# Finer block interleave in the node-side phases (normalise, transpose, product, bias, store) across the Vector, Scalar and Tensor engines

A Trainium2 kernel in raw Bass, reviewed for correctness before it was run.

## The reference

~~~python
import numpy as np
import jax
import jax.numpy as jnp
def _softmax(x, axis=-1):
    return jax.nn.softmax(x, axis=axis)
def _gelu(x):
    return jax.nn.gelu(x, approximate=True)
def _silu(x):
    return jax.nn.silu(x)
def _sigmoid(x):
    return jax.nn.sigmoid(x)
def _layernorm(x, axis=-1, eps=1e-05):
    m = jnp.mean(x, axis=axis, keepdims=True)
    v = jnp.var(x, axis=axis, keepdims=True)
    return (x - m) / jnp.sqrt(v + eps)
def _scatter_add(tgt, idx, src, axis=0):
    return tgt.at[idx].add(src)
def _segment_sum(src, seg, n):
    return jax.ops.segment_sum(src, seg, n)
kernel_name = 'mk_gnn_resnorm_d4_gnn_r8_55eafd'
def setup_inputs(seed: int=0):
    np.random.seed(seed)
    _w = jnp.asarray
    def _rec_inputs():
        import jax
        import jax.numpy as jnp
        _gk = jax.random.key(seed)
        x = -0.0003713 + 1 * jax.random.normal(jax.random.fold_in(_gk, 1), (6250, 256), jnp.float32)
        src = jax.random.randint(jax.random.fold_in(_gk, 2), (100000,), 0, 6250, jnp.int32)
        dst = jax.random.randint(jax.random.fold_in(_gk, 3), (100000,), 0, 6250, jnp.int32)
        _o = jnp.argsort(dst, stable=True)
        src = src[_o]
        dst = dst[_o]
        edge_attr_64 = 0.000312547 + 1.00004 * jax.random.normal(jax.random.fold_in(_gk, 12), (100000, 64), jnp.float32)
        edge_type_16 = jax.random.randint(jax.random.fold_in(_gk, 14), (100000,), 0, 16, jnp.int32)
        edge_weight1 = jax.random.uniform(jax.random.fold_in(_gk, 15), (100000, 1), jnp.float32, 0.0, 1)
        return (x, src, dst, edge_attr_64, edge_type_16, edge_weight1)
    x, src, dst, edge_attr_64, edge_type_16, edge_weight1 = _rec_inputs()
    def _L0_gnn_setup():
        import jax, jax.numpy as jnp
        import numpy as np
        N_NODES = 6250
        N_EDGES = 100000
        NUM_RELS = 16
        FEAT = 256
        OUT = 256
        key = jax.random.key(seed)
        ks = jax.random.split(key, 7)
        h = jax.random.normal(ks[0], (N_NODES, FEAT), dtype=jnp.float32)
        norm = jax.random.uniform(ks[1], (N_EDGES, 1), dtype=jnp.float32)
        weight = jax.random.normal(ks[2], (NUM_RELS, FEAT, OUT), dtype=jnp.float32) * 0.05
        gate_weight = jax.random.normal(ks[3], (NUM_RELS, FEAT, 1), dtype=jnp.float32) * 0.05
        src = jax.random.randint(ks[4], (N_EDGES,), 0, N_NODES)
        dst = jax.random.randint(ks[5], (N_EDGES,), 0, N_NODES)
        rel_type = jax.random.randint(ks[6], (N_EDGES,), 0, NUM_RELS)
        return {'h': h, 'norm': norm, 'weight': weight, 'gate_weight': gate_weight, 'src': src, 'dst': dst, 'rel_type': rel_type}
    _L0_gnn_all = _L0_gnn_setup()
    _L0_gnn_in = {k: v for k, v in _L0_gnn_all.items() if k in ('weight', 'gate_weight')}
    del _L0_gnn_all
    def _L1_gnn_setup():
        import jax, jax.numpy as jnp
        import numpy as np
        N_NODES = 12500
        N_EDGES = 200000
        D_IN = 256
        D_OUT = 256
        key = jax.random.key(seed)
        k1, k2, k3, k4 = jax.random.split(key, 4)
        x = jax.random.normal(k1, (N_NODES, D_IN), dtype=jnp.float32)
        edge_index = jax.random.randint(k2, (2, N_EDGES), 0, N_NODES, dtype=jnp.int64)
        W = jax.random.normal(k3, (D_OUT, D_IN), dtype=jnp.float32) * (1.0 / np.sqrt(D_IN))
        b = jax.random.normal(k4, (D_OUT,), dtype=jnp.float32) * 0.01
        return {'x': x, 'edge_index': edge_index, 'W': W, 'b': b}
    _L1_gnn_all = _L1_gnn_setup()
    _L1_gnn_in = {k: v for k, v in _L1_gnn_all.items() if k in ('W', 'b')}
    del _L1_gnn_all
    def _L2_gnn_setup():
        import jax, jax.numpy as jnp
        import numpy as np
        N, E, H, DE = (1250, 31250, 256, 64)
        EPS = 1e-05
        def _lin_init(k, fan_in, shape):
            s = 1.0 / np.sqrt(fan_in)
            return jax.random.uniform(k, shape, jnp.float32, -s, s)
        key = jax.random.key(seed)
        ks = jax.random.split(key, 12)
        x = jax.random.normal(ks[0], (N, H), jnp.float32)
        edge_index = jax.random.randint(ks[1], (2, E), 0, N)
        edge_attr = jax.random.normal(ks[2], (E, DE), jnp.float32)
        d_in = H + DE
        W1 = _lin_init(ks[3], d_in, (d_in, H))
        b1 = _lin_init(ks[4], d_in, (H,))
        W2 = _lin_init(ks[5], H, (H, H))
        b2 = _lin_init(ks[6], H, (H,))
        Wg = _lin_init(ks[7], d_in, (d_in, H))
        bg = _lin_init(ks[8], d_in, (H,))
        gamma = jnp.ones((H,), jnp.float32)
        beta = jnp.zeros((H,), jnp.float32)
        return {'x': x, 'edge_index': edge_index, 'edge_attr': edge_attr, 'W1': W1, 'b1': b1, 'W2': W2, 'b2': b2, 'Wg': Wg, 'bg': bg, 'gamma': gamma, 'beta': beta}
    _L2_gnn_all = _L2_gnn_setup()
    _L2_gnn_in = {k: v for k, v in _L2_gnn_all.items() if k in ('W1', 'b1', 'W2', 'b2', 'Wg', 'bg', 'gamma', 'beta')}
    del _L2_gnn_all
    def _L3_gnn_setup():
        import jax, jax.numpy as jnp
        import numpy as np
        N = 6250
        E = 200000
        D = 256
        H = 256
        EPS = 1e-05
        def _gnn_layer(x, row, col, W, b, g, beta):
            n = x.shape[0]
            neigh = x[col]
            agg = jax.ops.segment_sum(neigh, row, num_segments=n)
            deg = jax.ops.segment_sum(jnp.ones((row.shape[0],), x.dtype), row, num_segments=n)
            deg = jnp.maximum(deg, 1.0)[:, None]
            h = (x + agg / deg) @ W.T + b
            mu = jnp.mean(h, axis=-1, keepdims=True)
            var = jnp.mean(jnp.square(h - mu), axis=-1, keepdims=True)
            hn = (h - mu) * jax.lax.rsqrt(var + EPS) * g + beta
            return jax.nn.silu(hn)
        key = jax.random.key(seed)
        ks = jax.random.split(key, 12)
        x = jax.random.normal(ks[0], (N, D), dtype=jnp.float32)
        edge_index = jax.random.randint(ks[1], (2, E), 0, N, dtype=jnp.int32)
        s0 = 1.0 / np.sqrt(D)
        s1 = 1.0 / np.sqrt(H)
        W0 = jax.random.uniform(ks[2], (H, D), jnp.float32, -s0, s0)
        b0 = jax.random.uniform(ks[3], (H,), jnp.float32, -s0, s0)
        g0 = jnp.ones((H,), jnp.float32)
        beta0 = jnp.zeros((H,), jnp.float32)
        W1 = jax.random.uniform(ks[4], (H, H), jnp.float32, -s1, s1)
        b1 = jax.random.uniform(ks[5], (H,), jnp.float32, -s1, s1)
        g1 = jnp.ones((H,), jnp.float32)
        beta1 = jnp.zeros((H,), jnp.float32)
        return {'x': x, 'edge_index': edge_index, 'W0': W0, 'b0': b0, 'g0': g0, 'beta0': beta0, 'W1': W1, 'b1': b1, 'g1': g1, 'beta1': beta1}
    _L3_gnn_all = _L3_gnn_setup()
    _L3_gnn_in = {k: v for k, v in _L3_gnn_all.items() if k in ('W0', 'b0', 'g0', 'beta0', 'W1', 'b1', 'g1', 'beta1')}
    del _L3_gnn_all
    return {'x': x, 'src': src, 'dst': dst, 'edge_attr_64': edge_attr_64, 'edge_type_16': edge_type_16, 'edge_weight1': edge_weight1, 'L0_gnn_weight': _L0_gnn_in['weight'], 'L0_gnn_gate_weight': _L0_gnn_in['gate_weight'], 'L1_gnn_W': _L1_gnn_in['W'], 'L1_gnn_b': _L1_gnn_in['b'], 'L2_gnn_W1': _L2_gnn_in['W1'], 'L2_gnn_b1': _L2_gnn_in['b1'], 'L2_gnn_W2': _L2_gnn_in['W2'], 'L2_gnn_b2': _L2_gnn_in['b2'], 'L2_gnn_Wg': _L2_gnn_in['Wg'], 'L2_gnn_bg': _L2_gnn_in['bg'], 'L2_gnn_gamma': _L2_gnn_in['gamma'], 'L2_gnn_beta': _L2_gnn_in['beta'], 'L3_gnn_W0': _L3_gnn_in['W0'], 'L3_gnn_b0': _L3_gnn_in['b0'], 'L3_gnn_g0': _L3_gnn_in['g0'], 'L3_gnn_beta0': _L3_gnn_in['beta0'], 'L3_gnn_W1': _L3_gnn_in['W1'], 'L3_gnn_b1': _L3_gnn_in['b1'], 'L3_gnn_g1': _L3_gnn_in['g1'], 'L3_gnn_beta1': _L3_gnn_in['beta1']}
def reference(x, src, dst, edge_attr_64, edge_type_16, edge_weight1, L0_gnn_weight, L0_gnn_gate_weight, L1_gnn_W, L1_gnn_b, L2_gnn_W1, L2_gnn_b1, L2_gnn_W2, L2_gnn_b2, L2_gnn_Wg, L2_gnn_bg, L2_gnn_gamma, L2_gnn_beta, L3_gnn_W0, L3_gnn_b0, L3_gnn_g0, L3_gnn_beta0, L3_gnn_W1, L3_gnn_b1, L3_gnn_g1, L3_gnn_beta1):
    import jax
    import jax.numpy as jnp
    def _L0_gnn_ref(h, norm, weight, gate_weight, src, dst, rel_type):
        import jax, jax.numpy as jnp
        import numpy as np
        N_NODES = 6250
        N_EDGES = 100000
        NUM_RELS = 16
        FEAT = 256
        OUT = 256
        n_nodes = h.shape[0]
        all_msg = jnp.einsum('nf,rfo->rno', h, weight)
        msg = all_msg[rel_type, src] * norm
        all_gate = jnp.einsum('nf,rf->rn', h, gate_weight[..., 0])
        gate = jax.nn.sigmoid(all_gate[rel_type, src])[:, None]
        msg = msg * gate
        agg = jax.ops.segment_sum(msg, dst, num_segments=n_nodes)
        return jax.nn.relu(agg)
    def _L1_gnn_ref(x, edge_index, W, b):
        import jax, jax.numpy as jnp
        import numpy as np
        N_NODES = 12500
        N_EDGES = 200000
        D_IN = 256
        D_OUT = 256
        h = jnp.einsum('nd,od->no', x, W) + b
        row, col = (edge_index[0], edge_index[1])
        msgs = h[col]
        out = jax.ops.segment_sum(msgs, row, num_segments=h.shape[0])
        return out
    def _L2_gnn_ref(x, edge_index, edge_attr, W1, b1, W2, b2, Wg, bg, gamma, beta):
        import jax, jax.numpy as jnp
        import numpy as np
        N, E, H, DE = (1250, 31250, 256, 64)
        EPS = 1e-05
        def _lin_init(k, fan_in, shape):
            s = 1.0 / np.sqrt(fan_in)
            return jax.random.uniform(k, shape, jnp.float32, -s, s)
        src, dst = (edge_index[0], edge_index[1])
        ei = jnp.concatenate([x[src], edge_attr], axis=-1)
        core = jnp.maximum(ei @ W1 + b1, 0.0) @ W2 + b2
        gate = jax.nn.sigmoid(ei @ Wg + bg)
        msg = gate * core
        agg = jax.ops.segment_sum(msg, dst, num_segments=x.shape[0])
        out = agg + x
        mu = jnp.mean(out, axis=-1, keepdims=True)
        var = jnp.var(out, axis=-1, keepdims=True)
        out = (out - mu) * jax.lax.rsqrt(var + EPS) * gamma + beta
        return out
    def _L3_gnn_ref(x, edge_index, W0, b0, g0, beta0, W1, b1, g1, beta1):
        import jax, jax.numpy as jnp
        import numpy as np
        N = 6250
        E = 200000
        D = 256
        H = 256
        EPS = 1e-05
        def _gnn_layer(x, row, col, W, b, g, beta):
            n = x.shape[0]
            neigh = x[col]
            agg = jax.ops.segment_sum(neigh, row, num_segments=n)
            deg = jax.ops.segment_sum(jnp.ones((row.shape[0],), x.dtype), row, num_segments=n)
            deg = jnp.maximum(deg, 1.0)[:, None]
            h = (x + agg / deg) @ W.T + b
            mu = jnp.mean(h, axis=-1, keepdims=True)
            var = jnp.mean(jnp.square(h - mu), axis=-1, keepdims=True)
            hn = (h - mu) * jax.lax.rsqrt(var + EPS) * g + beta
            return jax.nn.silu(hn)
        row, col = (edge_index[0], edge_index[1])
        x = _gnn_layer(x, row, col, W0, b0, g0, beta0)
        x = _gnn_layer(x, row, col, W1, b1, g1, beta1)
        return x
    edge_index = jnp.stack([src, dst])
    x = _layernorm(x + _L0_gnn_ref(x, edge_weight1, L0_gnn_weight, L0_gnn_gate_weight, src, dst, edge_type_16), axis=-1)
    x = _layernorm(x + _L1_gnn_ref(x, edge_index, L1_gnn_W, L1_gnn_b), axis=-1)
    x = _layernorm(x + _L2_gnn_ref(x, edge_index, edge_attr_64, L2_gnn_W1, L2_gnn_b1, L2_gnn_W2, L2_gnn_b2, L2_gnn_Wg, L2_gnn_bg, L2_gnn_gamma, L2_gnn_beta), axis=-1)
    x = _layernorm(x + _L3_gnn_ref(x, edge_index, L3_gnn_W0, L3_gnn_b0, L3_gnn_g0, L3_gnn_beta0, L3_gnn_W1, L3_gnn_b1, L3_gnn_g1, L3_gnn_beta1), axis=-1)
    return x
_drawn_inputs = setup_inputs
def setup_inputs(seed=0):
    import zlib
    import numpy as np
    out = dict(_drawn_inputs(seed))
    spreads = {'L2_gnn_gamma': (1.0, 0.2),
     'L2_gnn_beta': (0.0, 0.1),
     'L3_gnn_g0': (1.0, 0.2),
     'L3_gnn_beta0': (0.0, 0.1),
     'L3_gnn_g1': (1.0, 0.2),
     'L3_gnn_beta1': (0.0, 0.1)}
    factors = {'L2_gnn_bg': 6.641}
    for name, (base, spread) in spreads.items():
        noise = np.random.default_rng([zlib.crc32(name.encode()), seed]).standard_normal(out[name].shape)
        drawn = base * np.exp(spread * noise) if base else spread * noise
        out[name] = jnp.asarray(drawn.astype(out[name].dtype))
    for name, factor in factors.items():
        out[name] = (out[name] * factor).astype(out[name].dtype)
    return out
~~~

## The kernel before

This version passed the check below.

Parts that the change does not touch are left out, as marked.

~~~python
from contextlib import ExitStack
import concourse.bass as bass
from concourse import mybir
ALU = mybir.AluOpType
ACT = mybir.ActivationFunctionType
F32 = mybir.dt.float32
I32 = mybir.dt.int32
R32 = mybir.dt.float32r
P = 128
N, D = 6250, 256
E, DE, R = 100000, 64, 16
KC = D // P
NB = 50
FULL = N // P
TAIL = N - FULL * P
EPP = 125
EPT = E // EPP
USED = FULL + 1
TILES = 832
SLOTS = TILES * P
U = 8
BODY = 2 * U
CH = 4
RING = BODY // CH
TURNS = TILES // BODY
SC = 16
SCHUNKS = EPT // SC
MORE_BLOCKS = 9
SPLIT = (0, 4, 19, 22, SCHUNKS // 2)
RW = 6
SW = 3
NI = 5
MS = 4
SUM_LAG = 4
LOW_LAG = 4
LATE = 12
AW = D + 1
EPS = 1e-5
TB = 7
assert NB % NI == 0 and NB % 2 == 0
assert TILES * P >= E + USED * (P - 1) and TILES % BODY == 0 and EPT % (2 * SC) == 0
class Chain:
# ... lines 43 to 49 left out
    def wait_for(self, k):
        self.eng.wait_ge(self.sem, self.base + k)
    def enter(self, i, per):
        self.outer, self.per = self.base + self.n, per
        self.base, self.n = self.outer + i * per, 0
    def leave(self, turns):
        assert self.n == self.per, (self.n, self.per)
        self.base, self.n = self.outer + turns * self.per, 0
def program(nc, x, src, dst, edge_attr, edge_type, edge_weight, w_rel, w_gate, w_l1, b_l1,
            w1, b1, w2, b2, wg, bg, gamma, beta, w_a, b_a, g_a, be_a, w_b, b_b, g_b, be_b, out):
    ctx = ExitStack()
    with ctx:
        def sb(name, shape, dt=F32):
            return ctx.enter_context(nc.sbuf_tensor(name, shape, dt))
        def sem(name):
            return ctx.enter_context(nc.semaphore(name))
        t_rel = nc.dram_tensor("t_rel", (NB * P * R, D), F32).ap()
        t_h = nc.dram_tensor("t_h", (NB * P, D), F32).ap()
        t_pg = nc.dram_tensor("t_pg", (NB * P, 2 * D), F32).ap()
        t_x3 = nc.dram_tensor("t_x3", (NB * P, D), F32).ap()
        t_y1 = nc.dram_tensor("t_y1", (NB * P, D), F32).ap()
        r_dst = nc.dram_tensor("r_dst", (SLOTS, RW), I32).ap()
        r_src = nc.dram_tensor("r_src", (SLOTS, SW), I32).ap()
        d_tb = nc.dram_tensor("d_tb", (3, TB * P), I32).ap()
        d_tf = nc.dram_tensor("d_tf", (1, TB * P), F32).ap()
        X = sb("X", [P, NB, D])
# ... lines 76 to 84 left out
        G = arena[:, :].rearrange("p (s n) -> p s n", s=U)
# ... lines 86 to 144 left out
        ps = [ctx.enter_context(nc.psum_tensor(f"ps{i}", [P, 512], F32)) for i in range(8)]
# ... lines 146 to 182 left out
        HALF = {0: 0, 1: 1, 2: 0, 3: 1, 4: 1}
        VIEW = [r_dst.rearrange("(p t) w -> p (t w)", p=P), r_src.rearrange("(p t) w -> p (t w)", p=P)]
        WORDS = [RW, SW]
        PER = [16 * CH if HALF[L] == 0 else 16 for L in range(5)]
        BEFORE = [TURNS * sum(PER[:L]) for L in range(5)]
        def X_(b):
            return X[:, bass.ds(b, 1), :].rearrange("p a w -> p (a w)")
        def X5(b):
            return X[:, bass.ds(b, NI), :]
        def acc5(b):
            return acc[:, bass.ds(b, NI), 0:D]
        def acc_(b, w=D):
            return acc[:, bass.ds(b, 1), 0:w].rearrange("p a w -> p (a w)")
        @block.sync
        def _(sp):
# ... lines 198 to 265 left out
            first_regs = [sp.alloc_register(f"first{j}") for j in range(BODY)]
            def record_chunks(L, features=False):
                k = HALF[L]
                w = CH * WORDS[k]
# ... lines 270 to 287 left out
            def store_blocks(L, table, buf, ready, credits):
                with sp.Fori(0, NB // 2) as c:
                    for par in range(2):
                        sp.wait_ge(ready, c * 2 + par + (1 + credits))
                        sp.dma_start(table[bass.ds((c * 2 + par) * P, P), :], buf[par])\
                          .then_inc(n[L][f"sto{par}"], 16)
            def store_from_X(L, table, m, ready, credits):
                rows_of = table.rearrange("(b p) f -> p b f", p=P)
                with sp.Fori(0, NB // m) as c:
                    sp.wait_ge(ready, c * m + (m + credits))
                    sp.dma_start(rows_of[:, bass.ds(c * m, m), :], X[:, bass.ds(c * m, m), :]).then_inc(n[L]["sto0"], 16)
            sp.wait_ge(prefilled, 16 * 8)
            scatter_chunks(1, 0, SPLIT[1])
# ... lines 301 to 328 left out
            record_chunks(4)
            sp.wait_ge(n[4]["mm"], NB + 2)
            with sp.Fori(0, NB // 2) as c:
                for par in range(2):
                    sp.wait_ge(x3_used, c * 2 + par + 1)
                    sp.dma_start(xs[:, par, :], t_x3[bass.ds((c * 2 + par) * P, P), :]).then_inc(x3_in[par], 16)
            rows_of = out[0:FULL * P, :].rearrange("(b p) f -> p b f", p=P)
            with sp.Fori(0, FULL // NI) as c:
                sp.wait_ge(out_ready, c * NI + NI)
                sp.dma_start(rows_of[:, bass.ds(c * NI, NI), :], X[:, bass.ds(c * NI, NI), :]).then_inc(n[4]["sto0"], 16)
            sp.wait_ge(out_ready, USED)
            o = FULL // NI * NI
# ... lines 341 to 344 left out
        def _(pool):
# ... lines 346 to 351 left out
            pool.iota(lane[:, :], [[1, P]], base=0, channel_multiplier=0,
                      allow_small_or_imprecise_dtypes=True).then_inc(consts, 1)
            pool.iota(tcol[:, :], [[1, TB]], base=0, channel_multiplier=TB,
                      allow_small_or_imprecise_dtypes=True).then_inc(consts, 1)
            pool.iota(recd[:, :, 4], [[1, EPT]], base=0, channel_multiplier=EPT).then_inc(consts, 1)
            pool.memset(recd[:, :, RW - 1], 0).then_inc(consts, 1)
# ... lines 358 to 374 left out
            def scatter(k, a, b):
                rw = WORDS[k]
                with pool.Fori(a, b) as c:
                    for par in range(2):
                        pool.wait_ge(scat_in[k][par], c * 16 + 16)
                        pool.sem_inc(went_on, 1)
                        for j in range(SC):
                            r = scat[:, par, j * rw:(j + 1) * rw]
                            pool.indirect_dma_start(out=(r_dst, r_src)[k], in_=r, in_offset=None,
                                                    out_offset=bass.IndirectOffsetOnAxis(ap=r[:, rw - 1:rw], axis=0))\
                                .then_inc(scattered[k][par], 16)
            def gather(L, table, column, width, features=False):
                rw = WORDS[HALF[L]]
                def turn(c, first=False):
                    for j in range(BODY):
                        q_, s, r = j // CH, j % U, rec[:, j * rw:(j + 1) * rw]
# ... lines 391 to 426 left out
            def stored(L):
                for k in ("sto0", "sto1") if L < 2 else ("sto0",):
                    pool.wait_ge(n[L][k], 16 * (NB // (2 if L < 2 else NI)) + 16)
            for par in range(2):
                pool.wait_ge(q[f"st{par}"], 16 * NB + 16)
            gather(0, t_rel, 0, D)
            scatter(1, SPLIT[2], SPLIT[3])
# ... lines 434 to 456 left out
        def _(dve):
            ch = Chain(dve, v_sem)
            V = nc.vector
# ... lines 460 to 593 left out
            def make_hot(L, T, j, c):
# ... lines 595 to 610 left out
                else:
                    V.tensor_scalar(onehot[:, s, :], lane[:, :], node, None, ALU.is_equal).then_inc(hot[L], 1)
            def add_tile(L, T, j, width, bank):
                b = dve.snap(blk_regs[j], min_val=0, max_val=USED - 1)
                dve.wait_ge(summed[L], T + 1)
                dve.wait_ge(done[L], T + BODY)
                a = acc_(b, width)
                V.tensor_tensor(a, a, bank[:, 0:width], ALU.add).then_inc(done[L], 1)
            def edge_adds(L, width):
                dve.wait_ge(acc_clear, L + 1)
                dve.wait_ge(tb_back, 64)
                LAG = 3
# ... lines 623 to 640 left out
            def gate_sum(c, jj):
                T, o = c * BODY + jj, jj % 2
                dve.wait_ge(e["gp"], T + 3)
                dve.wait_ge(e["sig"], T + 1)
                V.tensor_tensor(gs[:, o, :], ps[3 + o][:, 0:D], G[:, jj % U, D:2 * D], ALU.add).then_inc(e["gs"], 1)
            def message(c, jj):
                T, o = c * BODY + jj, jj % 2
                dve.wait_ge(e["sig"], T + 3)
                dve.wait_ge(e["core"], T + 3)
                dve.wait_ge(e["ml"], T + 1)
                V.tensor_tensor(msg[:, jj % MS, :], ps[5 + o][:, 0:D], sg[:, o, :], ALU.mult).then_inc(e["msg"], 1)
            def edge2_turn(c, first=False, last=False):
                if first:
                    load_blocks(0, c)
                for j in range(BODY):
                    if j == SUM_LAG and not first:
                        load_blocks(0, c)
                    make_hot(2, c * BODY + j, j, c)
                    if not (last and j == BODY - 1):
                        attr_low(c, j + 1)
                    hidden_low(c, j)
                    gate_sum(c, j)
                    if not first or j >= 1:
                        message(c, j - 1)
                    if not first or j >= SUM_LAG:
                        add_tile(2, c * BODY + (j - SUM_LAG), (j - SUM_LAG) % BODY, D, ps[7])
            def edge2():
                dve.wait_ge(acc_clear, 3)
                attr_low(0, 0)
                edge2_turn(0, first=True)
                with dve.Fori(1, TURNS - 1) as c:
                    edge2_turn(c)
                edge2_turn(TURNS - 1, last=True)
                message(TURNS - 1, BODY - 1)
                for j in range(BODY - SUM_LAG, BODY):
                    add_tile(2, (TURNS - 1) * BODY + j, j, D, ps[7])
            def finish_stats(L, which):
                ch.wait()
                s = stats[:, :, :]
                ch.step(V.tensor_tensor(lt[:, 0, :], s[:, :, 1], s[:, :, 4], ALU.add))
                ch.step(V.tensor_tensor(lt[:, 1, :], s[:, :, 1], s[:, :, 4], ALU.subtract))
                ch.step(V.tensor_tensor(rstd[:, :], s[:, :, 2], s[:, :, 5], ALU.add))
                ch.wait()
                ch.step(V.tensor_scalar(mean[:, :], lt[:, 0, :], 0.5, None, ALU.mult))
                ch.step(V.tensor_tensor(lt[:, 1, :], lt[:, 1, :], lt[:, 1, :], ALU.mult))
                ch.step(V.tensor_scalar(rstd[:, :], rstd[:, :], 1.0 / D, None, ALU.mult))
                ch.wait()
                ch.step(V.scalar_tensor_tensor(out=lt[:, 0, :], in0=lt[:, 1, :], scalar=0.25, in1=rstd[:, :],
                                               op0=ALU.mult, op1=ALU.add))
                ch.wait()
                dve.sem_inc(n[L]["var"], 1)
                dve.wait_ge(n[L]["std"], which + 1)
                ch.step(V.reciprocal(rstd[:, :], lt[:, 1, :]))
                ch.wait()
            def stat(b, of):
                V_out = stats[:, bass.ds(b, 1), :].rearrange("p a w -> p (a w)")
                ch.step(V.bn_stats(V_out, of))
            def normed(dst_ap, of, b):
                return V.tensor_scalar(dst_ap, of, mean[:, bass.ds(b, 1)], rstd[:, bass.ds(b, 1)],
                                       ALU.subtract, ALU.mult)
            def residual(L, relu):
                with dve.Fori(0, NB // NI) as c:
                    ch.enter(c, 1 + NI)
                    if relu:
                        ch.step(V.scalar_tensor_tensor(out=X5(c * NI), in0=acc5(c * NI), scalar=0.0, in1=X5(c * NI),
                                                       op0=ALU.max, op1=ALU.add))
                    else:
                        ch.step(V.tensor_tensor(X5(c * NI), acc5(c * NI), X5(c * NI), ALU.add))
                    ch.wait()
                    for i in range(NI):
                        stat(c * NI + i, X_(c * NI + i))
                    ch.leave(NB // NI)
                ch.wait()
            def two_deep(before, after, per):
                before(0)
                with dve.Fori(0, NB // 2 - 1) as c:
                    ch.enter(c, per)
                    before(c + 1)
                    after(c)
                    ch.leave(NB // 2 - 1)
                after(NB // 2 - 1)
            def normalise_and_bias(L, width, bias):
                S = n[L]
                def before(c):
                    for par in range(2):
                        T = c * 2 + par
                        dve.wait_ge(S["xsc"], T + 1)
                        dve.wait_ge(S["tp"], T + 1)
                        normed(xs[:, par, :], X_(T), T).then_inc(S["xs"], 1)
                def after(c):
                    for par in range(2):
                        T = c * 2 + par
                        dve.wait_ge(S["mm"], T + 3)
                        dve.wait_ge(S[f"sto{par}"], c * 16 + 16)
                        V.tensor_tensor(st[:, par, 0:width], ps[par][:, 0:width], bias, ALU.add).then_inc(S["st"], 1)
                two_deep(before, after, 0)
            edge_adds(0, D)
            dve.wait_ge(done[0], TILES + BODY)
            dve.wait_ge(s_ld["x"], 32)
            dve.wait_ge(s_ld["late"], 16 * LATE)
            residual(0, True)
            finish_stats(0, 0)
            dve.sem_inc(n[0]["accok"], 1)
            normalise_and_bias(0, D, rows["b_l1"][:, :])
            edge_adds(1, AW)
            dve.wait_ge(done[1], TILES + BODY)
            dve.wait_ge(n[0]["xsc"], NB + 2)
            residual(1, False)
            ch.step(V.tensor_scalar(rdeg[:, :], acc[:, :, D], 1.0, None, ALU.max))
            ch.wait()
            ch.step(V.reciprocal(rdeg[:, :], rdeg[:, :]))
            finish_stats(1, 0)
            dve.sem_inc(n[1]["accok"], 1)
            normalise_and_bias(1, 2 * D, bpg[:, :])
            edge2()
            dve.wait_ge(done[2], TILES + BODY)
            dve.wait_ge(n[1]["xsc"], NB + 2)
            with dve.Fori(0, NB // NI) as c:
                ch.enter(c, 1 + NI)
                ch.step(V.tensor_tensor(acc5(c * NI), acc5(c * NI), X5(c * NI), ALU.add))
                ch.wait()
                dve.sem_inc(xsum, 1)
                for i in range(NI):
                    stat(c * NI + i, acc_(c * NI + i))
                ch.leave(NB // NI)
            finish_stats(2, 0)
            with dve.Fori(0, NB // NI) as c:
                ch.enter(c, 3 * NI)
                for i in range(NI):
                    b = c * NI + i
                    ch.step(V.scalar_tensor_tensor(out=acc_(b), in0=acc_(b), scalar=mean[:, bass.ds(b, 1)],
                                                   in1=rows["gamma"][:, :], op0=ALU.subtract, op1=ALU.mult))
                dve.wait_ge(xbeta, c + 1)
                for i in range(NI):
                    b = c * NI + i
                    ch.wait_for(i + 1)
                    ch.step(V.scalar_tensor_tensor(out=acc_(b), in0=acc_(b), scalar=rstd[:, bass.ds(b, 1)],
                                                   in1=X_(b), op0=ALU.mult, op1=ALU.add))
                for i in range(NI):
                    ch.wait_for(NI + i + 1)
                    stat(c * NI + i, acc_(c * NI + i))
                ch.leave(NB // NI)
            finish_stats(2, 1)
            with dve.Fori(0, NB // NI) as c:
                for i in range(NI):
                    normed(X_(c * NI + i), acc_(c * NI + i), c * NI + i).then_inc(n[2]["xs"], 1)
            dve.wait_ge(n[2]["xs"], NB)
            dve.sem_inc(n[2]["accok"], 1)
            for L, bias, g, be in ((3, "b_a", "g_a", "be_a"), (4, "b_b", "g_b", "be_b")):
                S = n[L]
                edge_adds(L, D)
                dve.wait_ge(done[L], TILES + BODY)
                def before(c):
                    for par in range(2):
                        T = c * 2 + par
                        dve.wait_ge(S["tp"], T + 1)
                        V.scalar_tensor_tensor(out=xs[:, par, :], in0=acc_(T), scalar=rdeg[:, bass.ds(T, 1)],
                                               in1=X_(T), op0=ALU.mult, op1=ALU.add).then_inc(S["xs"], 1)
                def after(c):
                    for par in range(2):
                        T = c * 2 + par
                        dve.wait_ge(S["mm"], T + 3)
                        dve.wait_ge(S["xs"], T + 1)
                        V.tensor_tensor(acc_(T), ps[par][:, 0:D], rows[bias][:, :], ALU.add).then_inc(S["st"], 1)
                    for par in range(2):
                        T = c * 2 + par
                        dve.wait_ge(S["st"], T + 3)
                        stat(T, acc_(T))
                two_deep(before, after, 2)
                finish_stats(L, 0)
                def before(c):
                    m = ch.n
                    for par in range(2):
                        T = c * 2 + par
                        ch.step(V.scalar_tensor_tensor(out=acc_(T), in0=acc_(T), scalar=mean[:, bass.ds(T, 1)],
                                                       in1=rows[g][:, :], op0=ALU.subtract, op1=ALU.mult))
                    for par in range(2):
                        T = c * 2 + par
                        ch.wait_for(m + par + 1)
                        V.scalar_tensor_tensor(out=acc_(T), in0=acc_(T), scalar=rstd[:, bass.ds(T, 1)],
                                               in1=rows[be][:, :], op0=ALU.mult, op1=ALU.add).then_inc(S["ts"], 1)
                def after(c):
                    for par in range(2):
                        T = c * 2 + par
                        dve.wait_ge(S["sg"], T + 1)
                        V.tensor_tensor(X_(T), acc_(T), sg[:, par, :], ALU.mult).then_inc(S["ys"], 1)
                    if L == 4:
                        m = ch.n
                        for par in range(2):
                            T = c * 2 + par
                            dve.wait_ge(S["ys"], T + 3)
                            dve.wait_ge(x3_in[par], c * 16 + 16)
                            ch.step(V.tensor_tensor(X_(T), X_(T), xs[:, par, :], ALU.add))
                        for par in range(2):
                            T = c * 2 + par
                            ch.wait_for(m + par + 1)
                            dve.sem_inc(x3_used, 1)
                            stat(T, X_(T))
                two_deep(before, after, 2 if L == 3 else 6)
                if L == 3:
                    dve.wait_ge(S["ys"], NB + 2)
                    dve.sem_inc(S["accok"], 1)
            finish_stats(4, 1)
            with dve.Fori(0, NB // NI) as c:
                for i in range(NI):
                    normed(X_(c * NI + i), X_(c * NI + i), c * NI + i).then_inc(out_ready, 1)
        @block.scalar
        def _(act):
            A = nc.scalar
            def warm_sigmoid():
                A.activation(warm[:, :], zero[:, :], ACT.Sigmoid).then_inc(went_on, 1)
            def into_X(sem_, value, T, of):
                act.wait_ge(sem_, value)
                act.sem_inc(went_on, 1)
                return A.activation(X_(T), of, ACT.Copy)
            act.wait_ge(s_ld["x"], 32)
            act.wait_ge(raw_used, 1)
            warm_sigmoid()
            trows = t_rel.rearrange("(m r) d -> m (r d)", r=R)
            def copied(T, par):
                act.wait_ge(q["xt"], T + 1)
                act.sem_inc(went_on, 1)
                A.activation(xs[:, par, :], X_(T), ACT.Copy).then_inc(q["xs"], 1)
            def turned(T, par):
                act.wait_ge(q["xt"], T + 3)
                A.activation(xT[:, par, :, :], ps[4 + par][:, 0:D].rearrange("p (c n) -> p c n", c=KC), ACT.Copy)\
                    .then_inc(q["xtc"], 1)
            def gates(T, par):
                act.wait_ge(q["pg"], T + 1)
                A.activation(gate[:, par, :], ps[6][:, 0:R], ACT.Sigmoid).then_inc(q["gate"], 1)
            def relations(c, last_turn=False):
                for par in range(2):
                    T = c * 2 + par
                    ahead = not (last_turn and par == 1)
                    if ahead:
                        turned(T + 1, 1 - par)
                    if not last_turn:
                        copied(T + 2, par)
                    act.wait_ge(q["gate"], T + 2)
                    for g in range(R // 2):
                        h = g // 4
                        if g == R // 4 and ahead:
                            gates(T + 1, 1 - par)
                        act.wait_ge(q["pr"], T * (R // 2) + (g + 1))
                        if g % 4 == 0:
                            act.wait_ge(q[f"st{h}"], T * 16 + 16)
                        for r in range(2):
                            A.activation(stage[:, h, ((g % 4) * 2 + r) * D:((g % 4) * 2 + r + 1) * D],
                                         ps[g % 4][:, r * D:(r + 1) * D], ACT.Copy,
                                         scale=gate[:, par, 2 * g + r:2 * g + r + 1]).then_inc(q["ev"], 1)
                        if g % 4 == 3:
                            act.wait_ge(q["ev"], T * R + (8 * (h + 1) + 8))
                            act.dma_start(trows[bass.ds(T * P, P), h * 8 * D:(h + 1) * 8 * D], stage[:, h, :])\
                               .then_inc(q[f"st{h}"], 16)
            copied(0, 0)
            copied(1, 1)
            turned(0, 0)
            gates(0, 0)
            with act.Fori(0, NB // 2 - 1) as c:
                relations(c)
            relations(NB // 2 - 1, last_turn=True)
            def std(L, which):
                act.wait_ge(n[L]["var"], which + 1)
                A.activation(lt[:, 1, :], lt[:, 0, :], ACT.Sqrt, bias=epsc[:, 0:1]).then_inc(n[L]["std"], 1)
            def transposed(L, T, par):
                S = n[L]
                act.wait_ge(S["tp"], T + 3)
                act.wait_ge(S["mm"], T + 1)
                A.activation(xT[:, par, :, :], ps[6 + par][:, 0:D].rearrange("p (c n) -> p c n", c=KC), ACT.Copy)\
                    .then_inc(S["tpc"], 1)
            def node_plain(L):
                std(L, 0)
                with act.Fori(0, NB // 2) as c:
                    for par in range(2):
                        T = c * 2 + par
                        into_X(n[L]["xs"], T + 1, T, xs[:, par, :]).then_inc(n[L]["xsc"], 1)
                        transposed(L, T, par)
                    for par in range(2 if L == 0 else 0):
                        act.wait_ge(n[L]["st"], c * 2 + par + 3)
                        act.dma_start(t_h[bass.ds((c * 2 + par) * P, P), :], st[:, par, 0:D]).then_inc(n[L][f"sto{par}"], 16)
            node_plain(0)
            node_plain(1)
            def attr_high(T, jj):
                act.wait_ge(e["at"], T + 1)
                act.wait_ge(e["gp"], T + 1)
                A.activation(attrT[0:DE, jj % 2, :], ps[0][0:DE, 0:P], ACT.Copy).then_inc(e["atc"], 1)
            def message_high(T, jj):
                act.wait_ge(e["msg"], T + 3)
                act.wait_ge(done[2], T + 1 + BODY - MS)
                A.activation(mh[:, jj % MS, :], msg[:, jj % MS, :], ACT.Copy).then_inc(e["mh"], 1)
            def gate_of(T, jj):
                act.wait_ge(e["gs"], T + 1 + U)
                act.wait_ge(e["msg"], T + 1)
                A.activation(sg[:, jj % 2, :], gs[:, jj % 2, :], ACT.Sigmoid).then_inc(e["sig"], 1)
            def act_step(T, j, first=False, last=False):
                if not last:
                    attr_high(T + 1, j + 1)
                act.wait_ge(e["ht"], T + 1)
                act.wait_ge(e["core"], T + 1)
                A.activation(HTh[:, j % 2, :, :], ps[1 + j % 2][:, 0:D].rearrange("p (c n) -> p c n", c=KC), ACT.Relu)\
                    .then_inc(e["relu"], 1)
                if not first or j >= 1:
                    gate_of(T - 1, j - 1)
                if not first or j >= 2:
                    message_high(T - 2, j - 2)
            warm_sigmoid()
            attr_high(0, 0)
            for j in range(BODY):
                act_step(j, j, first=True)
            with act.Fori(1, TURNS - 1) as c:
                for j in range(BODY):
                    act_step(c * BODY + j, j)
            for j in range(BODY):
                act_step((TURNS - 1) * BODY + j, j, last=j == BODY - 1)
            gate_of(TURNS * BODY - 1, BODY - 1)
            for j in (BODY - 2, BODY - 1):
# ... lines 957 to 959 left out
            for L in (3, 4):
                S = n[L]
                with act.Fori(0, NB // 2) as c:
                    for par in range(2):
                        transposed(L, c * 2 + par, par)
                std(L, 0)
                warm_sigmoid()
                with act.Fori(0, NB // 2) as c:
                    for par in range(2):
                        T = c * 2 + par
                        act.wait_ge(S["ts"], T + 1)
                        act.wait_ge(S["ys"], T + 1)
                        act.sem_inc(went_on, 1)
                        A.activation(sg[:, par, :], acc_(T), ACT.Sigmoid).then_inc(S["sg"], 1)
            std(4, 1)
        @block.tensor
        def _(pe):
            T_ = nc.tensor
            pe.wait_ge(consts, 14)
            def bases(k):
                pe.wait_ge(counted, 2 - k)
                for h, m in enumerate((tri, ones)):
                    last = T_.matmul(ps[7][:, (2 * k + h) * P:(2 * k + h) * P + USED + 1], m[0:EPP, :],
                                     cnt[0:EPP, k, 0:USED + 1], start=True, stop=True)
                last.then_inc(based, 1)
            bases(1)
            pe.wait_ge(s_ld["wgate"], 16)
            pe.wait_ge(s_ld["wrel"], 32)
            def turned(T, par):
                pe.wait_ge(q["xs"], T + 1)
                pe.wait_ge(q["xtc"], T + 1)
                for k in range(KC):
                    last = T_.transpose(ps[4 + par][:, k * P:(k + 1) * P], xs[:, par, k * P:(k + 1) * P], ident[:, :])
                last.then_inc(q["xt"], 1)
            def gates(T, par):
                pe.wait_ge(q["xtc"], T + 3)
                pe.wait_ge(q["gate"], T + 1)
                for k in range(KC):
                    last = T_.matmul(ps[6][:, 0:R], xT[:, par, k, :], wgate[:, k, :], start=k == 0, stop=k == KC - 1)
                last.then_inc(q["pg"], 1)
            def relations(c, last_turn=False):
                for par in range(2):
                    T = c * 2 + par
                    ahead = not (last_turn and par == 1)
                    if ahead:
                        turned(T + 1, 1 - par)
                    for g in range(R // 2):
                        if g == R // 4 and ahead:
                            gates(T + 1, 1 - par)
                        pe.wait_ge(q["ev"], T * R + (2 * g + 2))
                        for k in range(KC):
                            last = T_.matmul(ps[g % 4][:, :], xT[:, par, k, :], wrel[:, k, g * 2 * D:(g + 1) * 2 * D],
                                             start=k == 0, stop=k == KC - 1)
                        last.then_inc(q["pr"], 1)
            turned(0, 0)
            gates(0, 0)
            with pe.Fori(0, MORE_BLOCKS) as c:
                relations(c)
            bases(0)
            with pe.Fori(MORE_BLOCKS, NB // 2 - 1) as c:
                relations(c)
            relations(NB // 2 - 1, last_turn=True)
            def rows_in(L, c, jj):
                pe.wait_ge(gathered[jj % U], (c * 2 + (jj // U + 1 + 2 * TURNS * L)) * 16)
            def edge_sums(L, width):
                with pe.Fori(0, TURNS) as c:
                    for j in range(BODY):
                        pe.wait_ge(hot[L], c * BODY + j + 1)
                        rows_in(L, c, j)
                        pe.wait_ge(done[L], c * BODY + j + (1 + BODY - 4))
                        rows_of = weighted[:, j % U, :] if L == 0 else onehot[:, j % U, :].bitcast(F32)
                        T_.matmul(ps[j % 4][:, 0:width], rows_of, G[:, j % U, 0:width],
                                  start=True, stop=True).then_inc(summed[L], 1)
            def transposes(L, T, par):
                S = n[L]
                pe.wait_ge(S["xs"], T + 1)
                pe.wait_ge(S["tpc"], T + 1)
                for k in range(KC):
                    last = T_.transpose(ps[6 + par][:, k * P:(k + 1) * P], xs[:, par, k * P:(k + 1) * P], ident[:, :])
                last.then_inc(S["tp"], 1)
            def products(L, weights, width):
                S = n[L]
                def multiply(c):
                    for par in range(2):
                        T = c * 2 + par
                        pe.wait_ge(S["tpc"], T + 3)
                        pe.wait_ge(S["st"], T + 1)
                        for k in range(KC):
                            last = T_.matmul(ps[par][:, 0:width], xT[:, par, k, :], weights[:, k, :],
                                             start=k == 0, stop=k == KC - 1)
                        last.then_inc(S["mm"], 1)
                for par in range(2):
                    transposes(L, par, par)
                with pe.Fori(0, NB // 2 - 1) as c:
                    for par in range(2):
                        transposes(L, c * 2 + (2 + par), par)
                    multiply(c)
                multiply(NB // 2 - 1)
            edge_sums(0, D)
            pe.wait_ge(s_ld["late"], 16 * LATE)
            products(0, wl1, D)
            pe.wait_ge(ones_in, 1)
            edge_sums(1, AW)
            pe.wait_ge(s_ld["last"], 16 * 4)
            products(1, wpg, 2 * D)
            def A(c, jj):
                pe.wait_ge(attr_in[jj // CH % RING], (c + (jj // BODY + 1)) * (16 * CH))
                pe.wait_ge(e["atl"], c * BODY + (jj + 1))
                pe.sem_inc(went_on, 1)
                T_.transpose(ps[0][0:DE, 0:P], attr[:, jj % BODY, :], ident[:, :]).then_inc(e["at"], 1)
            def B(c, jj):
                T, s = c * BODY + jj, jj % U
                rows_in(2, c, jj)
                pe.wait_ge(e["atl"], T + 2)
                pe.wait_ge(e["htl"], T + 1)
                for k in range(KC):
                    o = ps[1 + jj % 2][:, k * P:(k + 1) * P]
                    T_.matmul(o, G[:, s, k * P:(k + 1) * P], ident[:, :], is_transpose=True, start=True, stop=False)
                    T_.matmul(o, weh[:, k * P:(k + 1) * P], attrT[:, jj % 2, :], start=False, stop=False)
                    last = T_.matmul(o, wel[:, k * P:(k + 1) * P], attrT[:, jj % 2, :], start=False, stop=True)
                last.then_inc(e["ht"], 1)
                pe.wait_ge(e["gs"], T + U - 1)
                o = ps[3 + jj % 2][:, 0:D]
                T_.matmul(o, attrT[:, jj % 2, :], weh[:, D:2 * D], start=True, stop=False)
                T_.matmul(o, attrT[:, jj % 2, :], wel[:, D:2 * D], start=False, stop=True).then_inc(e["gp"], 1)
            def C(c, jj):
                T = c * BODY + jj
                pe.wait_ge(e["htl"], T + 3)
                pe.wait_ge(e["msg"], T + 1)
                o = ps[5 + jj % 2][:, 0:D]
                for k in range(KC):
                    for n_, (a, b) in enumerate(((HTh, w2h), (HTh, w2l), (HTl, w2h))):
                        T_.matmul(o, a[:, jj % 2, k, :], b[:, k, :], start=k == 0 and n_ == 0, stop=False)
                T_.matmul(o, ones_r[:, :], b2h[:, :], start=False, stop=True).then_inc(e["core"], 1)
            def D_(c, jj):
                T = c * BODY + jj
                pe.wait_ge(hot[2], T + 1)
                pe.wait_ge(e["ml"], T + 1 + MS)
                pe.wait_ge(done[2], T + BODY)
                T_.matmul(ps[7][:, 0:D], onehot[:, jj % U, :], mh[:, jj % MS, :], start=True, stop=False)
                T_.matmul(ps[7][:, 0:D], onehot[:, jj % U, :], ml[:, jj % MS, :], start=False, stop=True)\
                    .then_inc(summed[2], 1)
            def pe_turn(c, first=False, last=False):
                for j in range(BODY):
                    if not (last and j == BODY - 1):
                        A(c, j + 1)
                    B(c, j)
                    if not first or j >= 1:
                        C(c, j - 1)
                    if not first or j >= SUM_LAG:
                        D_(c, j - SUM_LAG)
            A(0, 0)
            pe_turn(0, first=True)
            with pe.Fori(1, TURNS - 1) as c:
                pe_turn(c)
            pe_turn(TURNS - 1, last=True)
            C(TURNS - 1, BODY - 1)
            for j in range(BODY - SUM_LAG, BODY):
# ... lines 1118 to 1121 left out
_OUT = ((N, D), "float32")
def kernel(x, src, dst, edge_attr_64, edge_type_16, edge_weight1, L0_gnn_weight, L0_gnn_gate_weight,
# ... lines 1124 to 1142 left out
    for name, a in given:
        a = np.ascontiguousarray(a)
        arrays[f"in_{name}"] = a
        args[name] = nc.dram_tensor(f"in_{name}", a.shape, mybir.dt.from_np(a.dtype), kind="ExternalInput").ap()
    args["out"] = nc.dram_tensor("out_0", _OUT[0], mybir.dt.from_np(np.dtype(_OUT[1])), kind="ExternalOutput").ap()
# ... lines 1148 to 1151 left out
~~~

## The change

The node phases of layers 0, 1, 3 and 4 push 50 blocks of 128 nodes through normalise or combine, transpose, product and bias, with two buffers per stage. They used to advance in pairs of blocks. The change makes each engine advance one block at a time: the Vector engine alternates `before(T + 2)` with `after(T)` in a new `rolling` helper, and the Tensor engine transposes one block ahead of each product. In layer 0 the Scalar engine issues the store of block T-1 right after it copies the transpose of block T. The arithmetic and the semaphores stay as they were, so the gain should come from shorter waits between engines.

~~~diff
--- before.py
+++ after.py
@@ -718,23 +718,30 @@
                     before(c + 1)
                     after(c)
                     ch.leave(NB // 2 - 1)
                 after(NB // 2 - 1)
+            def rolling(before, after, per):
+                for par in range(2):
+                    before(par, par)
+                with dve.Fori(0, NB // 2 - 1) as c:
+                    ch.enter(c, per)
+                    for par in range(2):
+                        before(c * 2 + (2 + par), par)
+                        after(c * 2 + par, par)
+                    ch.leave(NB // 2 - 1)
+                for par in range(2):
+                    after(NB - 2 + par, par)
             def normalise_and_bias(L, width, bias):
                 S = n[L]
-                def before(c):
-                    for par in range(2):
-                        T = c * 2 + par
-                        dve.wait_ge(S["xsc"], T + 1)
-                        dve.wait_ge(S["tp"], T + 1)
-                        normed(xs[:, par, :], X_(T), T).then_inc(S["xs"], 1)
-                def after(c):
-                    for par in range(2):
-                        T = c * 2 + par
-                        dve.wait_ge(S["mm"], T + 3)
-                        dve.wait_ge(S[f"sto{par}"], c * 16 + 16)
-                        V.tensor_tensor(st[:, par, 0:width], ps[par][:, 0:width], bias, ALU.add).then_inc(S["st"], 1)
-                two_deep(before, after, 0)
+                def before(T, par):
+                    dve.wait_ge(S["xsc"], T + 1)
+                    dve.wait_ge(S["tp"], T + 1)
+                    normed(xs[:, par, :], X_(T), T).then_inc(S["xs"], 1)
+                def after(T, par):
+                    dve.wait_ge(S["mm"], T + 3)
+                    dve.wait_ge(S[f"sto{par}"], T * 8 + (16 - 8 * par))
+                    V.tensor_tensor(st[:, par, 0:width], ps[par][:, 0:width], bias, ALU.add).then_inc(S["st"], 1)
+                rolling(before, after, 0)
             edge_adds(0, D)
             dve.wait_ge(done[0], TILES + BODY)
             dve.wait_ge(s_ld["x"], 32)
             dve.wait_ge(s_ld["late"], 16 * LATE)
@@ -789,25 +796,21 @@
             for L, bias, g, be in ((3, "b_a", "g_a", "be_a"), (4, "b_b", "g_b", "be_b")):
                 S = n[L]
                 edge_adds(L, D)
                 dve.wait_ge(done[L], TILES + BODY)
-                def before(c):
-                    for par in range(2):
-                        T = c * 2 + par
-                        dve.wait_ge(S["tp"], T + 1)
-                        V.scalar_tensor_tensor(out=xs[:, par, :], in0=acc_(T), scalar=rdeg[:, bass.ds(T, 1)],
-                                               in1=X_(T), op0=ALU.mult, op1=ALU.add).then_inc(S["xs"], 1)
-                def after(c):
-                    for par in range(2):
-                        T = c * 2 + par
-                        dve.wait_ge(S["mm"], T + 3)
-                        dve.wait_ge(S["xs"], T + 1)
-                        V.tensor_tensor(acc_(T), ps[par][:, 0:D], rows[bias][:, :], ALU.add).then_inc(S["st"], 1)
-                    for par in range(2):
-                        T = c * 2 + par
-                        dve.wait_ge(S["st"], T + 3)
-                        stat(T, acc_(T))
-                two_deep(before, after, 2)
+                def before(T, par):
+                    dve.wait_ge(S["tp"], T + 1)
+                    V.scalar_tensor_tensor(out=xs[:, par, :], in0=acc_(T), scalar=rdeg[:, bass.ds(T, 1)],
+                                           in1=X_(T), op0=ALU.mult, op1=ALU.add).then_inc(S["xs"], 1)
+                def after(T, par):
+                    dve.wait_ge(S["mm"], T + 3)
+                    dve.wait_ge(S["xs"], T + 1)
+                    V.tensor_tensor(acc_(T), ps[par][:, 0:D], rows[bias][:, :], ALU.add).then_inc(S["st"], 1)
+                    if par == 1:
+                        for b in (T - 1, T):
+                            dve.wait_ge(S["st"], b + 3)
+                            stat(b, acc_(b))
+                rolling(before, after, 2)
                 finish_stats(L, 0)
                 def before(c):
                     m = ch.n
                     for par in range(2):
@@ -909,16 +912,23 @@
                 A.activation(xT[:, par, :, :], ps[6 + par][:, 0:D].rearrange("p (c n) -> p c n", c=KC), ACT.Copy)\
                     .then_inc(S["tpc"], 1)
             def node_plain(L):
                 std(L, 0)
-                with act.Fori(0, NB // 2) as c:
+                def turn(c, first=False):
                     for par in range(2):
                         T = c * 2 + par
                         into_X(n[L]["xs"], T + 1, T, xs[:, par, :]).then_inc(n[L]["xsc"], 1)
                         transposed(L, T, par)
-                    for par in range(2 if L == 0 else 0):
-                        act.wait_ge(n[L]["st"], c * 2 + par + 3)
-                        act.dma_start(t_h[bass.ds((c * 2 + par) * P, P), :], st[:, par, 0:D]).then_inc(n[L][f"sto{par}"], 16)
+                        if L == 0 and not (first and par == 0):
+                            store(T - 1, 1 - par)
+                def store(T, par):
+                    act.wait_ge(n[L]["st"], T + 3)
+                    act.dma_start(t_h[bass.ds(T * P, P), :], st[:, par, 0:D]).then_inc(n[L][f"sto{par}"], 16)
+                turn(0, first=True)
+                with act.Fori(1, NB // 2) as c:
+                    turn(c)
+                if L == 0:
+                    store(NB - 1, 1)
             node_plain(0)
             node_plain(1)
             def attr_high(T, jj):
                 act.wait_ge(e["at"], T + 1)
@@ -1038,24 +1048,23 @@
                     last = T_.transpose(ps[6 + par][:, k * P:(k + 1) * P], xs[:, par, k * P:(k + 1) * P], ident[:, :])
                 last.then_inc(S["tp"], 1)
             def products(L, weights, width):
                 S = n[L]
-                def multiply(c):
-                    for par in range(2):
-                        T = c * 2 + par
-                        pe.wait_ge(S["tpc"], T + 3)
-                        pe.wait_ge(S["st"], T + 1)
-                        for k in range(KC):
-                            last = T_.matmul(ps[par][:, 0:width], xT[:, par, k, :], weights[:, k, :],
-                                             start=k == 0, stop=k == KC - 1)
-                        last.then_inc(S["mm"], 1)
-                for par in range(2):
-                    transposes(L, par, par)
+                def multiply(T, par):
+                    pe.wait_ge(S["tpc"], T + 3)
+                    pe.wait_ge(S["st"], T + 1)
+                    for k in range(KC):
+                        last = T_.matmul(ps[par][:, 0:width], xT[:, par, k, :], weights[:, k, :],
+                                         start=k == 0, stop=k == KC - 1)
+                    last.then_inc(S["mm"], 1)
+                transposes(L, 0, 0)
                 with pe.Fori(0, NB // 2 - 1) as c:
                     for par in range(2):
-                        transposes(L, c * 2 + (2 + par), par)
-                    multiply(c)
-                multiply(NB // 2 - 1)
+                        transposes(L, c * 2 + (1 + par), 1 - par)
+                        multiply(c * 2 + par, par)
+                transposes(L, NB - 1, 1)
+                for par in range(2):
+                    multiply(NB - 2 + par, par)
             edge_sums(0, D)
             pe.wait_ge(s_ld["late"], 16 * LATE)
             products(0, wl1, D)
             pe.wait_ge(ones_in, 1)
~~~

## The check

The check is the build for the chip, then a run in the instruction-level simulator with its race detector on. The run must end, and the outputs must be finite and agree with the reference within bounds. The ways it can end:

A. it passes
B. a data race: two accesses to the same memory (SBUF, PSUM or DRAM) that nothing orders, a PSUM bank conflict among them
C. a semaphore race: a wait that different increments can meet, or an increment or clear that is not ordered with a wait and can change what the wait sees
D. deadlock or hang: instructions wait on each other for ever, whether the build finds the cycle, the simulator stops, or the run times out
E. NaN or inf turns up in an output or on the way
F. wrong values: finite, but they differ from the reference by more than the check allows
G. a read of memory that was never written or still holds another tile's data, or an access out of bounds
H. the build refuses the kernel: no space, an operand or instruction that the hardware rules do not allow, or a check of the builder such as low-precision accumulation
I. the chip stops the program with an error

## The review, before the run

Several waits fix the starting credits. `xsc`, `tp`, `tpc`, `mm` and `st` begin at 2, as shown by the `T + 1` / `T + 3` pairs and the closing `NB + 2`. `xs` begins at 0 and `sto0`/`sto1` at 16.

**Deadlock.** Write b and a for the Vector `before` and `after`, t and m for transposes and multiply, X and C for `into_X` and `transposed`, and s for store.
- Vector: b0 b1, then b(T+2) a(T), ending a48 a49.
- Tensor: t0, then t(T+1) m(T), ending t49 m48 m49.
- Scalar, layer 0: X(T) C(T) s(T-1), ending s49.

Besides X(T), which needs b(T), the cross-engine needs are as follows.
- b(T+2) needs X(T) and t(T).
- t(T+1) needs b(T+1) and C(T-1).
- m(T) needs C(T) and a(T-2).
- C(T) needs t(T) and m(T-2).
- a(T) needs m(T) and s(T-2).
- s(T-1) needs a(T-1).

The tightest new link is X(T) behind s(T-2) on the Scalar queue. It needs a(T-2), which the Vector engine issues before b(T+1), so it cannot wait on b(T+2). m(T) now sits behind t(T+1), which needs b(T+1). That comes before a(T-1) in Vector order. Every chain falls to smaller indices.

At the start, t1 passes on the `tpc` credit of 2. At the end, m48 needs t49, then b49, which was issued in the last trip. Layer 1 stores from SP in unchanged block order. Layers 3 and 4 drop X and s and are looser.

**Counts.** The `rolling` loop runs c = 0..23, so b reaches 49 and a reaches 47, and the tail does 48 and 49. Tensor transposes cover 0, 1..48, 49, and products cover 0..47, 48, 49. Layer 0 `sto0` gets 25 stores (T = 0, 2, ..., 48). `sto1` gets 24 from `store(T - 1, 1 - par)` plus `store(NB - 1, 1)`, which makes 25. Both reach the `16 * 25 + 16` that `stored` expects. `T * 8 + (16 - 8 * par)` equals `c * 16 + 16` for both parities.

**Chain.** `per` is 0 in `normalise_and_bias` and 2 in layers 3 and 4, where both stats fall in the `par == 1` call. The assertion in `leave` holds, and the tail adds two steps outside the loop.

**Races.**
- `xs[par]`: rewritten after `tp >= T + 1`, and in layers 0 and 1 also after `xsc >= T + 1`, so both readers of block T-2 are finished.
- `xT[par]`: rewritten after `mm >= T + 1`.
- `ps[6 + par]`: guarded by `tpc >= T + 1`; `ps[par]` by `st >= T + 1`. Products and transposes use different banks, so the engines meet no bank conflict. Each accumulation pair stays contiguous, so no other start flag falls inside it.
- `st[par]`: rewritten only after the full 16 of the previous store on that parity. One DMA per semaphore is in flight, as the Trainium skill's "DMA: Bandwidth & Descriptors" page advises.
- `acc_(T)` in layers 3 and 4: overwritten after `S["xs"] >= T + 1`; each stat waits for `S["st"] >= b + 3`, so same-engine hazards are covered too.
- `X_(T)`: the Scalar write waits for `xs >= T + 1`, after the Vector read.
- Phase boundaries: the last two products and bias adds are still 48 and 49, so the hand-over to the next edge phase is unchanged. SP reloads `xs` only after `n[4]["mm"]` reaches `NB + 2`.

**Indices and Python.** `store` is defined before `turn` is called. `before` and `after` are rebound per use and called at once. `turn(0, first=True)` takes integer indices. Row slices stay within 6400.

**Numerics.** The operations, their order per block and their dtypes are the same.

**Least trust.** `store(T - 1, ...)` forms `bass.ds((c * 2 - 1) * P, P)`, a negative constant inside a dynamic DRAM offset. c starts at 1, so the value runs from 128 up to 47·128. Only a builder that ignored the lower loop bound would object. Subtracting from loop expressions already occurs in `gate_of(T - 1, ...)`, though there it feeds waits and not addresses.

Chances: A 89%, B 3%, C 2%, D 2%, E 0.3%, F 0.7%, G 0.5%, H 2%, I 0.5%.

Forecast: A

## The result

The version passed the check.

## Which parts matter

Each of these was run through the same check:

- the change without its part at lines 793 to 809 (from `def before(c):`) of the kernel before: passed the check
- the change without its part at lines 1042 to 1057 (from `def multiply(c):`) of the kernel before: deadlocked ("DeadlockException: Deadlock detected! / simulate(): machine quiescent with 5 timeline(s) still parked — deadlock: /   core 0 I-10770: parked on SemWait { wait: SyncWait { sync_type: semaphore, id: 173, ant_name: Some("done1"), wait_mode: sem_ge_reg, wait_value: None, wait_reg: Some("SP_tmp_454") }, receive_overhead_ns: 0 }")

## Why

The riskiest point was the order in which Vector and Tensor take turns. The second part-run shows that the Vector change depends on the Tensor change.

**Vector against Tensor.** `rolling` issues b0 b1, then b2 a0 b3 a1 in trip c = 0, where b is `before` and a is `after`. The new `products` issues t0, then t1 m0 t2 m1 in its trip c = 0, where t is `transposes` and m is `multiply`. In general m(T) sits behind t(T+1). t(T+1) waits for `S["xs"]` to reach T + 2, which b(T+1) supplies, and Vector issues b(T+1) before both a(T-1) and a(T). So a(T), which waits with `dve.wait_ge(S["mm"], T + 3)`, never stands in front of something m(T) needs.

Leaving out the `products` part keeps the old Tensor order: t0 t1, then t2 t3 m0 m1 in trip c = 0.
- Vector, trip c = 0: `after(0, 0)` comes before `before(3, 1)`. It waits for `mm` at 3. By the `NB + 2` waits `mm` starts at 2, so block 0 must be multiplied.
- Tensor, trip c = 0: the multiply of block 0 comes after the transposes of block 3. Those wait for `pe.wait_ge(S["xs"], T + 1)` at 4, and only b0, b1 and b2 have been issued.
- The fourth `xs` increment is `before(3, 1)`, which is behind `after(0, 0)`.

Vector waits for Tensor and Tensor waits for Vector. That run deadlocked. The message prints one of the five parked timelines, a wait on `done1` through an SP register. This fits a stop in layer 0's node phase, before layer 1's edge sums. The cycle itself is worked out from the code; the message does not print it.

**The opposite mix.** Leaving out the layer 3 and 4 Vector part passed. There Vector runs b2 b3 a0 a1 against the new Tensor order. b3 needs only t1, and t3 needs b3, which is already ahead of a0. In these layers the new Tensor order therefore serves both Vector orders, while of the two the old one serves only pairs.

**Scalar.** In layer 0, `store(T - 1, 1 - par)` waits for a(T-1). That add follows b(T+1), which needs only the copy into X and the transpose of block T-1, both already past. No cycle closes.

**Buffers.** Only the order moved, and the same semaphores still guard each buffer.
- `xs[:, par, :]` is rewritten after `tp` at T + 1, and in layers 0 and 1 also after `xsc`.
- `xT` is rewritten after `mm` at T + 1.
- `ps[par]` is rewritten after `st`, and `ps[6 + par]` after `tpc`.
- `st[:, par, ...]` waits for `T * 8 + (16 - 8 * par)`, which is 16c + 16 for both parities. Dropping the `8 * par` term would ask 8 too much on odd blocks, a value that only the next store could reach; this slip was not run.

**Counts.** Blocks 0 to 49 are each covered once on every engine. Layer 0 makes 25 stores per parity, the last odd one through `store(NB - 1, 1)`. Without that line, `sto1` would end 16 short of what `stored` waits for; not run.

**Not settled.** The Scalar reorder and the layer 0 and 1 Vector part were not left out alone. No timing is shown, so the gain is open.

## On a chip

No chip run is shown. The page "PSUM — Partial Sum Buffer" of the Trainium skill says that two engines meeting in one bank and quadrant raise an error. By the code, each PSUM hand-over inside the changed phases is semaphore-guarded and the banks in use at the same time differ, but whether the finer interleave is faster on a chip rests on nothing shown.

## The review in hindsight

The forecast was right. The deciding step was: "m(T) now sits behind t(T+1), which needs b(T+1). That comes before a(T-1) in Vector order." The part-run with the old `products` confirms that this was the right place to look. There the multiply of block 0 sits behind t3, which needs b3, and b3 comes after a0.

One emphasis was off. The review called the Scalar queue's "X(T) behind s(T-2)" the tightest new link. By the printed order that link has slack: even a store of block T placed straight after its own `transposed` closes no cycle (not run). The pairing of the Tensor and Vector orders got two short sentences and was not named as the place where a partial edit would hang. The least trust went to the offset `(c * 2 - 1) * P`, which the build accepted.

The counts of stores, products and chain steps hold as written.

## What to carry to other kernels

When two in-order engines feed each other, write both issue orders side by side. For each wait, check that the increment it needs is not queued behind a wait for something that the waiter itself issues only after that wait. Changing pair-wise steps to single steps on one engine alone can deadlock: here the new Vector order with the old Tensor order hung, while the old Vector order with the new Tensor order passed in layers 3 and 4. Check such lookahead changes in each combination, because the buffer guards can all be right while the issue order closes a cycle.
